# A change to a kernel

A Trainium2 kernel in raw Bass. Each change is traced through the code before it is run; then its result is given, and at the end why.

## The inputs

The reference program's inputs, by name, type and shape:

~~~text
x: float32 [4, 512, 128]
ctx_1024: float32 [4, 32, 128]
L0_attn_ln1_w: float32 [128]
L0_attn_ln2_w: float32 [128]
L0_attn_Wq: float32 [128, 128]
L0_attn_Wk: float32 [128, 128]
L0_attn_Wv: float32 [128, 128]
L0_attn_Wg: float32 [128, 128]
L0_attn_Wo: float32 [128, 128]
L0_attn_gamma: float32 [16]
L0_attn_gn_w: float32 [128]
L0_attn_gn_b: float32 [128]
L0_attn_gate_w: float32 [352, 128]
L0_attn_up_w: float32 [352, 128]
L0_attn_down_w: float32 [128, 352]
L0_xattn_W_q: float32 [128, 128]
L0_xattn_W_k: float32 [128, 128]
L0_xattn_W_v: float32 [128, 128]
L0_xattn_W_o: float32 [128, 128]
L0_ffn_Wr: float32 [128, 8]
L0_ffn_br: float32 [8]
L0_ffn_W1: float32 [8, 128, 512]
L0_ffn_b1: float32 [8, 512]
L0_ffn_W2: float32 [8, 512, 128]
L0_ffn_b2: float32 [8, 128]
L0_ffn_gamma: float32 [128]
L0_ffn_beta: float32 [128]
L0_ffn_token_mask: int32 [4, 256]
~~~

## The kernel

This version passes the check below. Parts that the changes do not touch are left out, as marked.

~~~python
from contextlib import ExitStack
import numpy as np
import concourse.bass as bass
from concourse import mybir
F32 = mybir.dt.float32
BF16 = mybir.dt.bfloat16
I32 = mybir.dt.int32
ALU = mybir.AluOpType
ACT = mybir.ActivationFunctionType
AX = mybir.AxisListType.X
P = 128
NB, T, D = 4, 512, 128
N = NB * T
NT = N // P
TB = T // P
H = 16
DH = D // H
HG = 4
# ... lines 19 to 24 stand in the diff
FB = FF // P
CAP = (N * 5 // 4 + NE - 1) // NE
CH = [128, 128, CAP - 256]
SLOT_A, SLOT_B = 32, CAP // 32
FAR = 4096
BITS = 30
ROUNDS = BITS // 2
PV = 32 + HJ
# ... lines 33 to 40 stand in the diff
    _at += _n
NCONST = _at
W1COLS = {n: (i * 128, 128) for i, n in enumerate(["q", "k", "v", "g", "o"])}
W2COLS = {}
_at = 0
for _name, _n in [("gate", INNER), ("up", INNER), ("down", 3 * 128), ("xq", 128), ("xk", 128), ("xv", 128),
                  ("xo", 128), ("ctx", NB * KC), ("ctxrep", NB * HJ * KC), ("router", NE)]:
    W2COLS[_name] = (_at, _n)
    _at += _n
# ... lines 50 to 60 stand in the diff
        jobs.append((key, sem, value))
    job(("ck",), "ck_ready", 1)
    for b in range(NB):
        job(("cv", b), "cv_ready", b + 1)
# ... lines 65 to 86 stand in the diff
        if b < NB:
            for m in range(3):
                job(("ga", b, m), "silu_ready", 3 * b + m + 1)
# ... lines 90 to 125 left out
def decoder_layer(nc, x, consts, bits, w1, w2, vecs, ew1, ew2, out):
    ctx = ExitStack()
    with ctx:
        def sb(name, shape, dt=F32):
            return ctx.enter_context(nc.sbuf_tensor(name, shape, dt))
        sems = {}
        def sem(name):
            if name not in sems:
                sems[name] = ctx.enter_context(nc.semaphore(name))
            return sems[name]
        ring = [ctx.enter_context(nc.psum_tensor(f"ring{i}", [P, 512], F32)) for i in range(6)]
        ybank = [ctx.enter_context(nc.psum_tensor(f"ybank{i}", [P, 512], F32)) for i in range(2)]
        jobs = plan_psum()
        seq = {key: n for n, (key, _, _) in enumerate(jobs)}
        def bank(key):
            return ring[seq[key] % 6]
        def room(pe, key):
            n = seq[key] - 6
            if n >= 0:
                pe.wait_ge(sem(jobs[n][1]), jobs[n][2])
        bank_full = [sem(f"bank_full{i}") for i in range(6)]
        def filled(eng, key):
            eng.wait_ge(bank_full[seq[key] % 6], seq[key] // 6 + 1)
# ... lines 149 to 151 left out
        Hb = sb("Hb", [P, NT, D])
        HT = sb("HT", [P, N])
        QT = sb("QT", [P, N])
        BIG = sb("BIG", [P, HJ * N])
# ... lines 156 to 168 stand in the diff
        W1 = sb("W1", [P, 5 * 128])
# ... lines 170 to 176 stand in the diff
        stats = sb("stats", [P, NT, 6])
        rstd = sb("rstd", [P, NT])
# ... lines 179 to 184 stand in the diff
        ATT = V
        X3 = GT[:].rearrange("p (t d) -> p t d", d=D)
        OT = M
# ... lines 188 to 194 left out
        def const(name, a=0, n=None):
            at, width = CONST[name]
            return C[:, at + a:at + a + (width if n is None else n)]
        def wa(name, a=0, n=None):
            at, width = W1COLS[name]
            return W1[:, at + a:at + a + (width if n is None else n)]
        def wb(name, a=0, n=None):
            at, width = W2COLS[name]
            return W2[:, at + a:at + a + (width if n is None else n)]
        def vec(name, a=0, n=None):
            at, width = VEC[name]
            return VC[:, at + a:at + a + (width if n is None else n)]
        def tiles(b):
            return slice(TB * b, TB * b + TB)
        def toks(b):
            return slice(T * b, T * b + T)
# ... lines 211 to 217 stand in the diff
        RB = PB[:, 0:2, :].rearrange("p s c -> p (s c)")
        logits = RB[:, 0:128].rearrange("p (t e) -> p t e", e=NE)
        rtmp = RB[:, 128:256].rearrange("p (t e) -> p t e", e=NE)
# ... lines 221 to 233 left out
        posT = PB[:, 3, 0:128]
        posI = PB[:, 3, 128:256].bitcast(I32)
        posA = PB[:, 3, 256:384]
# ... lines 237 to 243 stand in the diff
        key_te = PB[:, 4, 0:128].rearrange("p (t e) -> p t e", e=NE)
        X3F = V
        idx = sb("idx", [P, NE, 3], I32)
        XE = QT[:, 0:9 * (D + NE)].rearrange("p (s c d) -> p s c d", s=3, d=D + NE)
        XET = QT[:, 9 * (D + NE):9 * (D + NE) + 2 * CAP].rearrange("p (s c) -> p s c", s=2)
        H1A = [M[:, 0:FB * CAP].rearrange("p (f c) -> p f c", f=FB),
               QD[:, 0:FB * CAP].rearrange("p (f c) -> p f c", f=FB)]
# ... lines 251 to 256 stand in the diff
            sp.dma_start(C[:], consts).then_inc(sem("in_const"), 16)
            xv = x.rearrange("(t p) d -> p t d", p=P)
            for b in range(NB):
                sp.dma_start(X[:, tiles(b), :], xv[:, tiles(b), :]).then_inc(sem(f"in_x{b}"), 16)
                if b == 0:
                    sp.dma_start(VC[:], vecs).then_inc(sem("in_vec"), 16)
# ... lines 263 to 269 stand in the diff
                sp.wait_ge(sem("x3_ready"), b + 1)
                for dst in (rows[:, 0:D], acc):
                    sp.dma_start(dst.rearrange("(t p) d -> p t d", p=P)[:, tiles(b), :],
                                 X3[:, tiles(b), :]).then_inc(sem("x3_stored"), 16)
            sp.wait_ge(sem("gates_ready"), 1)
            sp.dma_start(rows[:, D:D + NE].rearrange("(t p) e -> p t e", p=P), key_te).then_inc(sem("x3_stored"), 16)
            sp.wait_ge(sem("added"), 16 * 3 * NE)
            for b in range(NB):
                sp.dma_start(AM[:, tiles(b), :], acc.rearrange("(t p) d -> p t d", p=P)[:, tiles(b), :]).then_inc(
                    sem(f"in_sum{b}"), 16)
            for b in range(NB):
                sp.wait_ge(sem("fin_ready"), b + 1)
                sp.dma_start(out.rearrange("(t p) d -> p t d", p=P)[:, tiles(b), :],
                             FIN[:, tiles(b), :]).then_inc(sem("stored"), 16)
# ... lines 284 to 314 stand in the diff
                nc.gpsimd.tensor_tensor(XX[:, tiles(b), :], X[:, tiles(b), :], X1[:, tiles(b), :],
                                        ALU.add).then_inc(sem("xx_ready"), 1)
            pool.wait_ge(sem("x3T_ready"), NB)
# ... lines 318 to 320 left out
            def gather(e):
# ... lines 322 to 324 left out
                for c in range(3):
                    nc.gpsimd.indirect_dma_start(
                        out=XE[0:CH[c], e % 3, c, :], out_offset=None, in_=rows,
                        in_offset=bass.IndirectOffsetOnAxis(ap=idx[0:CH[c], e, c:c + 1], axis=0),
                        bounds_check=N - 1, oob_is_err=False).then_inc(sem(f"gathered{e % 3}"), 16)
# ... lines 330 to 354 left out
        def _(pe):
            def transposes(key, src, n=TB):
                room(pe, key)
                for t in range(n):
                    last = nc.tensor.transpose(bank(key)[:, t * P:(t + 1) * P], src(t), const("ident"))
                last.then_inc(bank_full[seq[key] % 6], 1)
            def done(key, last):
                last.then_inc(bank_full[seq[key] % 6], 1)
# ... lines 363 to 374 left out
            def token_layout(key, b, w):
                room(pe, key)
                for t in range(TB):
                    s = TB * b + t
                    last = nc.tensor.matmul(bank(key)[:, t * D:(t + 1) * D], HT[:, s * P:(s + 1) * P], w,
# ... lines 380 to 386 left out
                token_layout(("kt", b), b, wa("k"))
                token_layout(("v", b), b, wa("v"))
            for b in range(NB):
# ... lines 390 to 448 stand in the diff
                    for t in range(TB):
                        last = nc.tensor.matmul(bank(key)[:, t * D:(t + 1) * D],
                                                YG[:, b % 2, t * P:(t + 1) * P], wa("o"), start=True, stop=True)
# ... lines 452 to 455 left out
            for b in range(NB + 1):
# ... lines 457 to 464 left out
                if b:
# ... lines 466 to 468 left out
                    for t in range(TB):
                        for m in range(3):
                            last = nc.tensor.matmul(bank(key)[:, t * D:(t + 1) * D],
# ... lines 472 to 484 left out
            for s in range(NT + 5):
# ... lines 486 to 494 left out
                if 3 <= s < NT + 3:
# ... lines 496 to 498 left out
                    for g in range(HG):
                        last = nc.tensor.matmul(bank(key)[:, g * PV:(g + 1) * PV],
# ... lines 501 to 507 left out
            for b in range(NB):
# ... lines 509 to 511 left out
                for t in range(TB):
                    s = TB * b + t
                    last = nc.tensor.matmul(bank(key)[:, t * D:(t + 1) * D], OT[:, s * P:(s + 1) * P], wb("xo"),
# ... lines 515 to 543 left out
            for g in range(NE // 2):
# ... lines 545 to 547 left out
                for e in (2 * g, 2 * g + 1):
                    o = bank(key)[0:SLOT_A, (e % 2) * SLOT_B:(e % 2 + 1) * SLOT_B]
                    for t in range(NT):
                        n = e * NT + t
                        nc.tensor.matmul(o, OA[:, n, :], OHI[:, n, :], start=(t == 0), stop=False)
                        last = nc.tensor.matmul(o, OA[:, n, :], OLO[:, n, :], start=False, stop=(t == NT - 1))
# ... lines 554 to 579 left out
        def _(act):
            chain = [0]
            def link(ins):
                chain[0] += 1
                ins.then_inc(sem("act_step"), 1)
                act.wait_ge(sem("act_step"), chain[0])
            def inv_sqrt(dst, tmp, src, name, scale, eps):
                link(nc.scalar.activation(tmp, src, ACT.Ln, bias=const(eps), scale=scale))
                nc.scalar.activation(dst, tmp, ACT.Exp, scale=-0.5).then_inc(sem(name), 1)
            act.preload_act_table_set("natural_log_exp_and_others")
# ... lines 590 to 608 stand in the diff
            for b in range(NB):
                filled(act, ("hT", b))
                nc.scalar.activation(HT[:, toks(b)], bank(("hT", b))[:], ACT.Copy,
# ... lines 612 to 625 stand in the diff
                if b >= 2:
                    act.wait_ge(sem("yg_ready"), b - 1)
                nc.scalar.activation(YN[:, b % 2, :], ybank[b % 2][:], ACT.Identity, bias=gs[:, b, 7:8],
                                     scale=gs[:, b, 6:7]).then_inc(sem("yn_ready"), 1)
# ... lines 630 to 632 left out
            for b in range(NB):
                filled(act, ("h2T", b))
                nc.scalar.activation(HT[:, toks(b)], bank(("h2T", b))[:], ACT.Copy,
                                     scale=vec("ln2")).then_inc(sem("h2T_ready"), 1)
# ... lines 637 to 677 left out
            for e in range(NE):
                for f in range(FB):
# ... lines 680 to 682 left out
                    nc.scalar.activation(H1A[e % 2][:, f, :], bank(("h1", e, f))[:, 0:CAP], ACT.Gelu,
                                         bias=vec("b1", e * FB + f, 1)).then_inc(sem("h1_ready"), 1)
            act.preload_act_table_set("natural_log_exp_and_others")
            def apply(b, dst, which, name):
                act.wait_ge(sem(f"{which}_shift"), b + 1)
                for t in range(TB * b, TB * b + TB):
                    last = nc.scalar.activation(dst[:, t, :], AM[:, t, :], ACT.Identity, bias=lnv[:, t:t + 1],
                                                scale=rstd[:, t:t + 1])
                last.then_inc(sem(name), 1)
# ... lines 692 to 701 left out
        def _(dve):
            chain = [0]
            def link(ins):
                chain[0] += 1
# ... lines 706 to 719 stand in the diff
                    sem(name), 1)
            for b in range(NB):
# ... lines 722 to 725 left out
            for b in range(NB):
                dve.wait_ge(sem("rms_rstd"), b + 1)
# ... lines 728 to 735 stand in the diff
                filled(dve, ("cv", b))
                tt(VX[:, b, :, 0:32].rearrange("p g (j e) -> p g j e", j=HJ),
                   bank(("cv", b))[:, 0:D].rearrange("p (g j e) -> p g j e", g=HG, j=HJ),
                   const("keyhead").unsqueeze(1).unsqueeze(3).to_broadcast([P, HG, HJ, DH]), ALU.mult).then_inc(
                       sem("cv_ready"), 1)
            nc.vector.tensor_copy(VX[:, :, :, 32:PV].rearrange("p b g j -> p (b g) j"),
# ... lines 742 to 806 stand in the diff
            for b in range(NB):
                dve.wait_ge(sem("x1_ready"), b + 1)
# ... lines 809 to 811 left out
            for b in range(NB):
                dve.wait_ge(sem("rms2_rstd"), b + 1)
                tt(Hb[:, tiles(b), :], X1[:, tiles(b), :], rstd[:, tiles(b)].unsqueeze(2).to_broadcast([P, TB, D]),
                   ALU.mult).then_inc(sem("h2_ready"), 1)
            def layer_stats(b, src, which):
                for t in range(TB * b, TB * b + TB):
                    last = nc.vector.bn_stats(stats[:, t, :], src[:, t, :])
                link(last)
                for t in range(TB * b, TB * b + TB):
                    last = nc.vector.bn_aggr(mv[:, t, :], stats[:, t, :])
                last.then_inc(sem(f"{which}_stats"), 1)
            def layer_apply(b, dst, src, which):
                dve.wait_ge(sem(f"{which}_rstd"), b + 1)
                dve.wait_ge(sem(f"{which}_stats"), b + 1)
                for t in range(TB * b, TB * b + TB):
                    last = ts(dst[:, t, :], src[:, t, :], mv[:, t, 0:1], rstd[:, t:t + 1], ALU.subtract, ALU.mult)
                return last
            def mlp_out(b):
                filled(dve, ("dn", b))
                dve.wait_ge(sem("xx_ready"), b + 1)
                tt(R[:, tiles(b), :], by_tile(bank(("dn", b))[:]), XX[:, tiles(b), :], ALU.add).then_inc(
# ... lines 833 to 835 left out
            for b in range(NB):
                for m in range(3):
# ... lines 838 to 842 left out
                    tt(A[0:MB[m], 3 * (b % 2) + m, :], bank(("up", b, m))[0:MB[m], :], SG[0:MB[m], n % 2, :],
                       ALU.mult).then_inc(sem("a_ready"), 1)
# ... lines 845 to 851 stand in the diff
                   CK[:, b * KC:(b + 1) * KC].unsqueeze(1).to_broadcast([P, H, KC]),
                   const("head").unsqueeze(2).to_broadcast([P, H, KC]), ALU.mult).then_inc(sem("kx_ready"), 1)
            for b in range(NB):
                layer_apply(b, X2, R, "ln1").then_inc(sem("x2_ready"), 1)
            def cross_out(s):
# ... lines 857 to 861 left out
                tt(ATT[:, s, :].rearrange("p (g j e) -> p g j e", g=HG, j=HJ),
                   pv[:, :, 0:32].rearrange("p g (j e) -> p g j e", j=HJ),
                   xden[:, s % 2, :].rearrange("p (g j) -> p g j", g=HG).unsqueeze(3).to_broadcast([P, HG, HJ, DH]),
                   ALU.mult).then_inc(sem("att_ready"), 1)
# ... lines 866 to 884 left out
                layer_apply(b, X3, R, "ln2").then_inc(sem("x3_ready"), 1)
            link(nc.vector.tensor_copy(onesb[:], const("same_expert")))
# ... lines 887 to 993 left out
            for b in range(NB + 2):
# ... lines 995 to 1004 left out
                if 1 <= b <= NB:
                    dve.wait_ge(sem("ln3_applied"), b)
                    tt(AM[:, tiles(b - 1), :], AM[:, tiles(b - 1), :],
                       vec("fg").unsqueeze(1).to_broadcast([P, TB, D]), ALU.mult).then_inc(sem("scaled_ready"), 1)
def constants():
    c = np.zeros((P, NCONST), np.float32)
    i, j = np.arange(P)[:, None], np.arange(P)[None, :]
    def put(name, value):
        at, n = CONST[name]
        c[:, at:at + n] = value
# ... lines 1015 to 1026 stand in the diff
    put("iota_a", np.arange(SLOT_A))
    put("iota_b", np.arange(SLOT_B))
    put("token_hi", P * np.arange(NT) - FAR)
# ... lines 1030 to 1039 left out
def kernel(**inputs):
# ... lines 1041 to 1043 left out
    def attn(n):
        return a["L0_attn_" + n]
# ... lines 1046 to 1052 left out
    w2 = np.concatenate([attn("gate_w").T, attn("up_w").T, down.reshape(P, -1)]
                        + [a["L0_xattn_W_" + n].T for n in "qkvo"]
                        + [ctx.reshape(D, -1), ctxrep.reshape(D, -1), a["L0_ffn_Wr"]], 1)
    def row(v):
# ... lines 1057 to 1062 stand in the diff
    ew2 = a["L0_ffn_W2"].reshape(NE, FB, P, D).transpose(2, 0, 1, 3)
    arrays = {"x_dram": a["x"].reshape(N, D), "const_dram": c, "bits_dram": bits, "w1_dram": w1, "w2_dram": w2,
              "vec_dram": vecs, "ew1_dram": ew1, "ew2_dram": ew2}
# ... lines 1066 to 1073 left out
~~~

## The check

Each version is built for the chip and then run in the instruction-level simulator with its race detector on. The run must end, and the outputs must be finite and agree with the reference within bounds. A version can fail by a data race, a semaphore race, a deadlock, NaN or inf, wrong values, a read of memory that it has not written, or a refusal by the build. The simulator fills memory that was never written with NaN and refuses most reads of bytes that still belong to an earlier tile.

## Change 1, to the kernel above

~~~diff
--- before.py
+++ after.py
@@ -19,6 +19,12 @@
 HJ = H // HG
 INNER = 352
 MB = [128, 128, 96]
+CS = 64
+TC = T // CS
+NPAIR = H // 2
+SC = 4
+NS = N // (CS * SC)
+SB = NS // NB
 KC = 32
 NE, TOPK = 8, 2
 FF = 512
@@ -33,8 +39,8 @@
 SCALE = float(DH) ** -0.5
 CONST = {}
 _at = 0
-for _name, _n in [("ident", 128), ("blockdiag", 128), ("headmean", 128), ("causal", 128), ("dist", 128),
-                  ("after", 128), ("same_expert", 128), ("earlier_tile", 128), ("left", 1), ("quad", HJ),
+for _name, _n in [("ident", 128), ("blockdiag", 128), ("headmean", 128), ("causal", CS), ("dist", CS),
+                  ("after", CS), ("same_expert", 128), ("earlier_tile", 128), ("left", 1), ("quad", HJ),
                   ("head", H), ("keyhead", HJ), ("iota_a", SLOT_A), ("iota_b", SLOT_B), ("token_hi", NT), ("token_lo", 1),
                   ("iota_e", NE), ("eps6", 1), ("eps5", 1), ("ones", 128)]:
     CONST[_name] = (_at, _n)
@@ -50,11 +56,18 @@
 NW2 = _at
 VEC = {}
 _at = 0
-for _name, _n in [("ln1", 1), ("ln2", 1), ("gnw", 1), ("gnb", 1), ("gamma_col", 1), ("gamma_row", H),
+for _name, _n in [("ln1", 1), ("ln2", 1), ("gnw", 1), ("gnb", 1), ("gamma_col", 1), ("gamma_row", H), ("gamma_pair", NPAIR),
                   ("br", NE), ("fg", D), ("fb", D), ("b1", NE * FB), ("b2", NE * D)]:
     VEC[_name] = (_at, _n)
     _at += _n
 NVEC = _at
+def states(u, half):
+    chunks = [SC * u + 2 * k + half for k in range(SC // 2)]
+    return [c for c in chunks if c % TC < TC - 1]
+def state_number(c):
+    return (TC - 1) * (c // TC) + c % TC
+def last_state(u, half):
+    return state_number(states(u, half)[-1])
 def plan_psum():
     jobs = []
     def job(key, sem, value):
@@ -65,22 +78,22 @@
     for b in range(NB):
         job(("hT", b), "hT_ready", b + 1)
     for b in range(NB):
-        job(("q", b), "q_ready", b + 1)
-        job(("k", b), "kexp_ready", b + 1)
+        job(("q", b), "qd_ready", b + 1)
+        job(("k", b), "klo_ready", b + 1)
         job(("kt", b), "kd_ready", b + 1)
-        job(("v", b), "v_ready", b + 1)
+        job(("v", b), "vlo_ready", b + 1)
     for b in range(NB):
         job(("g", b), "g_ready", b + 1)
-    for s in range(NT + 4):
-        if s < NT:
+    for u in range(NS + 4):
+        if u < NS:
             for g in range(HG):
-                job(("s", s, g), "p_ready", HG * s + g + 1)
-            if s % TB < TB - 1:
-                job(("kv", s), "state_ready", (TB - 1) * (s // TB) + s % TB + 1)
-        if s >= 5 and s % TB == 1:
-            job(("gn", s // TB - 1), "gn_var", s // TB)
-        if s >= 7 and s % TB == 3:
-            job(("o", s // TB - 1), "x1_ready", s // TB)
+                job(("s", u, g), "p_ready", HG * u + g + 1)
+            for half in range(2):
+                job(("kv", u, half), "raw_ready", last_state(u, half) + 1)
+        if u >= 3 and u % 2 == 1 and u < 3 + 2 * NB:
+            job(("gn", (u - 3) // 2), "gn_var", (u - 1) // 2)
+        if u >= 5 and u % 2 == 1:
+            job(("o", (u - 5) // 2), "x1_ready", (u - 3) // 2)
     for b in range(NB):
         job(("h2T", b), "h2T_ready", b + 1)
     for b in range(NB + 1):
@@ -156,13 +169,16 @@
         QD = sb("QD", [P, N])
         KD = sb("KD", [P, NT, D])
         V = sb("V", [P, NT, D])
-        VZ = sb("VZ", [P, 4, H * D])
+        VZB = sb("VZB", [P, 4 * 2 * N], BF16)[:]
+        VZ = VZB.bitcast(F32).rearrange("p (s c) -> p s c", s=4)
         GT = sb("GT", [P, N])
         M = sb("M", [P, H * P])
         X1 = sb("X1", [P, NT, D])
         PB = sb("PB", [P, 8, 512])
         SQ = sb("SQ", [P, 2, 512])
-        ST = sb("ST", [P, NB * (TB - 1), D])
+        SR = sb("SR", [P, 2, D])
+        SM = sb("SM", [P, 4, D])
+        P32 = sb("P32", [P, 3, 512])
         YN = sb("YN", [P, 2, 512])
         YG = sb("YG", [P, 2, 512])
         C = sb("C", [P, NCONST])
@@ -170,7 +186,7 @@
         W2 = sb("W2", [P, NW2])
         VC = sb("VC", [P, NVEC])
         BT = sb("BT", [P, 3 * ROUNDS], I32)
-        DQ = sb("DQ", [P, P])
+        DQ = sb("DQ", [P, CS])
         DK = sb("DK", [P, P])
         small = sb("small", [P, 256])
         mv = sb("mv", [P, NT, 2])
@@ -179,6 +195,14 @@
         lnv = sb("lnv", [P, NT])
         CK = sb("CK", [P, NB * KC])
         VX = sb("VX", [P, NB, HG, PV])
+        QP = QT[:].bitcast(BF16).rearrange("p (w n) -> p w n", w=2)
+        KE = BIG[:].bitcast(BF16).rearrange(
+            "p (w c j s) -> p w c j s", w=2, j=HJ, s=CS)
+        KP = YG[:].rearrange("p s c -> p (s c)").bitcast(BF16).rearrange("p (s w n) -> p s w n", s=2, w=2)
+        VP = Hb[:].rearrange("p t d -> p (t d)").bitcast(BF16).rearrange("p (w t d) -> p w t d", w=2, d=D)
+        PP = PB[:].rearrange("p s c -> p (s c)").bitcast(BF16).rearrange("p (w s c) -> p w s c", w=2, c=512)
+        VS = VZB.rearrange(
+            "p (u i w r d) -> p u i w r d", u=2, i=SC, w=2, r=NPAIR)
         R = QD[:].rearrange("p (t d) -> p t d", d=D)
         X2 = KD
         XX = VZ[:, 3, :].rearrange("p (t d) -> p t d", d=D)
@@ -211,7 +235,8 @@
         def by_tile(ap):
             return ap.rearrange("p (t d) -> p t d", d=D)
         e_row, lg_row = small[:, 0:H], small[:, 16:16 + H]
-        e_col, lg_col, g128 = small[:, 32:33], small[:, 33:34], small[:, 34:35]
+        e_col, lg_col, g64 = small[:, 32:33], small[:, 33:34], small[:, 34:35]
+        e_pair, lg_pair = small[:, 150:158], small[:, 158:166]
         gs = small[:, 36:68].rearrange("p (b c) -> p b c", b=NB)
         xmax = small[:, 80:112].rearrange("p (s h) -> p s h", s=2)
         xden = small[:, 112:144].rearrange("p (s h) -> p s h", s=2)
@@ -237,7 +262,6 @@
         posB = PB[:, 3, 384:512]
         onesb = sb("onesb", [P, P], BF16)
         cntb = sb("cntb", [P, 4], BF16)
-        VZB = VZ[:].rearrange("p s c -> p (s c)").bitcast(BF16)
         OA = VZB[:, 0:P * SLOT_A].rearrange("p (n a) -> p n a", a=SLOT_A)
         OB, OHI, OLO = [VZB[:, P * (SLOT_A + k * SLOT_B):P * (SLOT_A + (k + 1) * SLOT_B)].rearrange(
             "p (n b) -> p n b", b=SLOT_B) for k in range(3)]
@@ -251,6 +275,11 @@
         YE = PB[:, 5:7, :].rearrange("p s c -> p (s c)")[:, 0:6 * D].rearrange("p (s d) -> p s d", d=D)
         AM = KD
         FIN = HT[:].rearrange("p (t d) -> p t d", d=D)
+        def strips(u, half, part, head):
+            base = VS[CS * head:CS * head + CS, u % 2, half, part, 0, DH * head:DH * head + DH]
+            chunk = SC // 2 * 2 * NPAIR * D
+            return bass.AP(base.tensor, base.offset, [list(base.ap[0]), [chunk, SC // 2], [D + 2 * DH, NPAIR],
+                                                      [1, DH]])
         block = ctx.enter_context(nc.Block())
         @block.sync
         def _(sp):
@@ -263,7 +292,7 @@
                     sp.dma_start(W1[:], w1).then_inc(sem("in_w1"), 16)
             sp.dma_start(W2[:], w2).then_inc(sem("in_w2"), 16)
             sp.dma_start(BT[:], bits).then_inc(sem("in_bits"), 16)
-            sp.wait_ge(sem("av_done"), NT)
+            sp.wait_ge(sem("av_done"), NB * TC)
             sp.dma_start(EW1, ew1).then_inc(sem("in_ew"), 16)
             sp.dma_start(EW2, ew2).then_inc(sem("in_ew"), 16)
             for b in range(NB):
@@ -284,31 +313,38 @@
             sp.wait_ge(sem("stored"), 16 * NB)
         @block.gpsimd
         def _(pool):
-            nc.gpsimd.memset(VZ[:], 0.0).then_inc(sem("vz_zero"), 1)
+            nc.gpsimd.memset(VZ, 0.0).then_inc(sem("vz_zero"), 1)
             pool.wait_ge(sem("vz_zero"), 1)
-            def q_decay(b):
-                pool.wait_ge(sem("q_ready"), b + 1)
-                pool.wait_ge(sem("dq_ready"), 1)
-                nc.gpsimd.tensor_tensor(by_tile(QD[:, toks(b)]), by_tile(QT[:, toks(b)]),
-                                        DQ[:].unsqueeze(1).to_broadcast([P, TB, P]), ALU.mult).then_inc(
-                                            sem("qd_ready"), 1)
-            def spread_v(s):
-                pool.wait_ge(sem("v_ready"), s // TB + 1)
-                if s >= 4:
-                    pool.wait_ge(sem("av_done"), s - 3)
-                if s >= 4:
-                    pool.wait_ge(sem("vz_ready"), s - 3)
-                dst = VZ[:, s % 4, 0:H * D].rearrange("p (h c) -> p h c", h=H)
-                strip = bass.AP(dst.tensor, dst.offset, [list(dst.ap[0]), [D + DH, H], [1, DH]])
-                nc.gpsimd.tensor_copy(strip, V[:, s, :].rearrange("p (h e) -> p h e", h=H)).then_inc(
-                    sem("vz_ready"), 1)
-            for b in range(NB):
-                q_decay(b)
-                if b == 0:
-                    for s in range(4):
-                        spread_v(s)
-            for s in range(4, NT):
-                spread_v(s)
+            def spread_v(u):
+                pool.wait_ge(sem("vlo_ready"), u // SB + 1)
+                if u >= 2:
+                    pool.wait_ge(sem("av_done"), SC * (u - 1))
+                    pool.wait_ge(sem("vz_ready"), 8 * (u - 1))
+                for part in range(2):
+                    for half in range(2):
+                        for head in range(2):
+                            src = VP[CS * half:CS * half + CS, part, 2 * u:2 * u + 2, :].rearrange(
+                                "p t (r a e) -> p t r a e", a=2, e=DH)[:, :, :, head, :]
+                            nc.gpsimd.tensor_copy(strips(u, half, part, head), src).then_inc(sem("vz_ready"), 1)
+                            pool.wait_ge(sem("vz_ready"), 8 * u + 4 * part + 2 * half + head + 1)
+            def mask_state(c):
+                n = state_number(c)
+                pool.wait_ge(sem("raw_ready"), n + 1)
+                if c > 2:
+                    pool.wait_ge(sem("av_done"), c - 2)
+                if n:
+                    pool.wait_ge(sem("state_ready"), n)
+                nc.gpsimd.tensor_tensor(SM[:, c % 4, :], SR[:, c % 2, :], const("blockdiag"), ALU.mult).then_inc(
+                    sem("state_ready"), 1)
+            spread_v(0)
+            for u in range(NS):
+                if u + 1 < NS and u < 1:
+                    spread_v(u + 1)
+                for c in range(SC * u, SC * u + SC):
+                    if c % TC < TC - 1:
+                        mask_state(c)
+                if u >= 1 and u + 1 < NS:
+                    spread_v(u + 1)
             for b in range(NB):
                 pool.wait_ge(sem("x1_ready"), b + 1)
                 pool.wait_ge(sem("h2_ready"), b + 1)
@@ -390,59 +426,70 @@
                 key = ("g", b)
                 room(pe, key)
                 done(key, nc.tensor.matmul(bank(key)[:], wa("g"), HT[:, toks(b)], start=True, stop=True))
-            def scores(s):
-                pe.wait_ge(sem("kexp_ready"), s // TB + 1)
-                pe.wait_ge(sem("q_ready"), s // TB + 1)
+            PARTS = ((0, 0), (0, 1), (1, 0))
+            def scores(u):
+                pe.wait_ge(sem("kexp_ready"), u // SB + 1)
+                pe.wait_ge(sem("qd_ready"), u // SB + 1)
                 for g in range(HG):
-                    key = ("s", s, g)
+                    key = ("s", u, g)
                     room(pe, key)
-                    q = slice(32 * g, 32 * g + 32)
-                    for j in range(HJ):
-                        last = nc.tensor.matmul(bank(key)[:, j * P:(j + 1) * P],
-                                                BIG[q, j * N + s * P:j * N + (s + 1) * P],
-                                                QT[q, s * P:(s + 1) * P], start=True, stop=True)
+                    rows32 = slice(32 * g, 32 * g + 32)
+                    for i in range(SC):
+                        at = slice(CS * (SC * u + i), CS * (SC * u + i + 1))
+                        for r in range(2):
+                            for wk, wq in PARTS:
+                                last = nc.tensor.matmul(bank(key)[:, (2 * i + r) * CS:(2 * i + r + 1) * CS],
+                                                        KE[rows32, wk, SC * u + i, 2 * r:2 * r + 2, :].rearrange(
+                                                            "p j s -> p (j s)"),
+                                                        QP[rows32, wq, at], start=(wk == wq == 0), stop=(wk == 1))
                     done(key, last)
-            def chunk_state(s):
-                key = ("kv", s)
-                pe.wait_ge(sem("kd_ready"), s // TB + 1)
-                pe.wait_ge(sem("v_ready"), s // TB + 1)
-                room(pe, key)
-                done(key, nc.tensor.matmul(bank(key)[:, 0:D], KD[:, s, :], V[:, s, :], start=True, stop=True))
-            def retained(s):
-                b, c = s // TB, s % TB
-                if c == 0 and b >= 2:
+            def chunk_states(u):
+                pe.wait_ge(sem("kd_ready"), u // SB + 1)
+                pe.wait_ge(sem("v_ready"), u // SB + 1)
+                for half in range(2):
+                    key = ("kv", u, half)
+                    room(pe, key)
+                    here = slice(CS * half, CS * half + CS)
+                    for k, c in enumerate(states(u, half)):
+                        last = nc.tensor.matmul(bank(key)[:, k * D:(k + 1) * D], KD[here, c // 2, :],
+                                                V[here, c // 2, :], start=True, stop=True)
+                    done(key, last)
+            def retained(c):
+                b, u, i = c // TC, c // SC, c % SC
+                if c % TC == 0 and b >= 2:
                     pe.wait_ge(sem("yn_ready"), b - 1)
-                y = ybank[b % 2][:, c * P:(c + 1) * P]
-                if c:
-                    pe.wait_ge(sem("state_ready"), (TB - 1) * b + c)
-                    pe.wait_ge(sem("qd_ready"), b + 1)
-                    nc.tensor.matmul(y, ST[:, (TB - 1) * b + c - 1, :], QD[:, s * P:(s + 1) * P],
-                                     start=True, stop=False)
-                pe.wait_ge(sem("vz_ready"), s + 1)
-                for g in range(HG):
-                    pe.wait_ge(sem("p_ready"), HG * s + g + 1)
-                    for j in range(HJ):
-                        h = HJ * g + j
-                        last = nc.tensor.matmul(y, VZ[:, s % 4, h * D:(h + 1) * D],
-                                                PB[:, HG * (s % 2) + g, j * P:(j + 1) * P],
-                                                start=(c == 0 and h == 0), stop=(h == H - 1))
+                y = ybank[b % 2][:, (c % TC) * CS:(c % TC + 1) * CS]
+                if c % TC:
+                    pe.wait_ge(sem("state_ready"), state_number(c - 1) + 1)
+                    nc.tensor.matmul(y, SM[:, (c - 1) % 4, :], QD[:, c * CS:(c + 1) * CS], start=True, stop=False)
+                pe.wait_ge(sem("vz_ready"), 8 * (u + 1))
+                for r in range(NPAIR):
+                    g = r // 2
+                    if i == 0 and r % 2 == 0:
+                        pe.wait_ge(sem("plo_ready"), HG * u + g + 1)
+                    for wv, wp in PARTS:
+                        at = (2 * i + r % 2) * CS
+                        last = nc.tensor.matmul(y, VS[:, u % 2, i, wv, r, :],
+                                                PP[:, wp, HG * (u % 2) + g, at:at + CS],
+                                                start=(c % TC == 0 and r == wv == wp == 0),
+                                                stop=(r == NPAIR - 1 and wv == 1))
                 last.then_inc(sem("av_done"), 1)
-            for s in range(NT + 4):
-                if s < NT:
-                    scores(s)
-                    if s % TB < TB - 1:
-                        chunk_state(s)
-                if 1 <= s <= NT:
-                    retained(s - 1)
-                if s >= 5 and s % TB == 1:
-                    b = s // TB - 1
+            for u in range(NS + 4):
+                if u < NS:
+                    scores(u)
+                    chunk_states(u)
+                if 1 <= u <= NS:
+                    for c in range(SC * (u - 1), SC * u):
+                        retained(c)
+                if u >= 3 and u % 2 == 1 and u < 3 + 2 * NB:
+                    b = (u - 3) // 2
                     key = ("gn", b)
                     room(pe, key)
                     pe.wait_ge(sem("gn_part"), b + 1)
                     done(key, nc.tensor.matmul(bank(key)[:, 0:2], const("headmean"), gs[:, b, 0:2],
                                                start=True, stop=True))
-                if s >= 7 and s % TB == 3:
-                    b = s // TB - 1
+                if u >= 5 and u % 2 == 1:
+                    b = (u - 5) // 2
                     key = ("o", b)
                     room(pe, key)
                     pe.wait_ge(sem("yg_ready"), b + 1)
@@ -590,19 +637,21 @@
             act.wait_ge(sem("in_const"), 16)
             act.wait_ge(sem("in_vec"), 16)
             nc.scalar.activation(e_row, vec("gamma_row"), ACT.Exp, scale=-1.0).then_inc(sem("e_ready"), 1)
+            nc.scalar.activation(e_pair, vec("gamma_pair"), ACT.Exp, scale=-1.0).then_inc(sem("e_ready"), 1)
             nc.scalar.activation(e_col, vec("gamma_col"), ACT.Exp, scale=-1.0).then_inc(sem("e_ready"), 1)
-            act.wait_ge(sem("e1_ready"), 2)
+            act.wait_ge(sem("e1_ready"), 3)
+            link(nc.scalar.activation(lg_pair, e_pair, ACT.Ln))
             link(nc.scalar.activation(lg_row, e_row, ACT.Ln))
             link(nc.scalar.activation(lg_col, e_col, ACT.Ln))
             link(nc.scalar.mul(small[:, 144:145], lg_col, -1.0))
-            nc.scalar.activation(g128, lg_col, ACT.Exp, scale=-float(P)).then_inc(sem("g128_ready"), 1)
+            nc.scalar.activation(g64, lg_col, ACT.Exp, scale=-float(CS)).then_inc(sem("g64_ready"), 1)
             nc.scalar.activation(DQ[:], const("after"), ACT.Exp, scale=small[:, 144:145]).then_inc(sem("dq_ready"), 1)
             link(nc.scalar.mul(small[:, 145:146], const("left"), -1.0))
             nc.scalar.activation(DK[:].rearrange("p (h d) -> p h d", h=H),
                                  lg_row.unsqueeze(2).to_broadcast([P, H, DH]), ACT.Exp,
                                  scale=small[:, 145:146]).then_inc(sem("dk_ready"), 1)
             act.wait_ge(sem("logmask_ready"), 1)
-            nc.scalar.activation(M[:], M[:], ACT.Exp, scale=-1.0).then_inc(sem("mask_exp"), 1)
+            nc.scalar.activation(M[:, 0:512], M[:, 0:512], ACT.Exp, scale=-1.0).then_inc(sem("mask_exp"), 1)
             for b in range(NB):
                 act.wait_ge(sem("rms_sum"), b + 1)
                 inv_sqrt(rstd[:, tiles(b)], lnv[:, tiles(b)], mv[:, tiles(b), 0], "rms_rstd", 1.0 / D, "eps6")
@@ -612,14 +661,30 @@
                                      scale=vec("ln1")).then_inc(sem("hT_ready"), 1)
             for b in range(NB):
                 filled(act, ("q", b))
-                nc.scalar.copy(QT[:, toks(b)], bank(("q", b))[:]).then_inc(sem("q_ready"), 1)
+                nc.scalar.copy(QP[:, 0, toks(b)], bank(("q", b))[:]).then_inc(sem("q_ready"), 1)
+                filled(act, ("k", b))
+                if b >= 2:
+                    act.wait_ge(sem("kexp_ready"), b - 1)
+                nc.scalar.copy(KP[:, b % 2, 0, :], bank(("k", b))[:]).then_inc(sem("k_ready"), 1)
                 filled(act, ("v", b))
+                nc.scalar.copy(VP[:, 0, tiles(b), :], by_tile(bank(("v", b))[:])).then_inc(sem("vhi_ready"), 1)
                 nc.scalar.copy(V[:, tiles(b), :], by_tile(bank(("v", b))[:])).then_inc(sem("v_ready"), 1)
             for b in range(NB):
                 filled(act, ("g", b))
                 nc.scalar.activation(GT[:, toks(b)], bank(("g", b))[:], ACT.Sigmoid).then_inc(sem("g_ready"), 1)
             act.preload_act_table_set("natural_log_exp_and_others")
-            for b in range(NB):
+            for u in range(NS + 4):
+                for g in range(HG) if u < NS else []:
+                    n = HG * u + g
+                    act.wait_ge(sem("p_ready"), n + 1)
+                    if u >= 2:
+                        act.wait_ge(sem("av_done"), SC * (u - 1))
+                    nc.scalar.copy(PP[:, 0, n % 8, :], P32[:, n % 3, :]).then_inc(sem("phi_ready"), 1)
+                if u < 3 or u % 2 == 0:
+                    continue
+                b = (u - 3) // 2
+                if b >= NB:
+                    continue
                 act.wait_ge(sem("gn_var"), b + 1)
                 inv_sqrt(gs[:, b, 5:6], gs[:, b, 4:5], gs[:, b, 3:4], "gn_rstd", -1.0, "eps5")
                 act.wait_ge(sem("gn_affine"), b + 1)
@@ -706,14 +771,17 @@
                 ins.then_inc(sem("dve_step"), 1)
                 dve.wait_ge(sem("dve_step"), chain[0])
             tt, ts, stt = nc.vector.tensor_tensor, nc.vector.tensor_scalar, nc.vector.scalar_tensor_tensor
-            dve.wait_ge(sem("e_ready"), 2)
+            dve.wait_ge(sem("e_ready"), 3)
+            link(ts(e_pair, e_pair, 1e19, None, ALU.min))
+            ts(e_pair, e_pair, 1.0, None, ALU.add).then_inc(sem("e1_ready"), 1)
             link(ts(e_row, e_row, 1e19, None, ALU.min))
             ts(e_row, e_row, 1.0, None, ALU.add).then_inc(sem("e1_ready"), 1)
             link(ts(e_col, e_col, 1e19, None, ALU.min))
             ts(e_col, e_col, 1.0, None, ALU.add).then_inc(sem("e1_ready"), 1)
-            dve.wait_ge(sem("g128_ready"), 1)
-            tt(M[:].rearrange("p (h t) -> p h t", h=H), const("dist").unsqueeze(1).to_broadcast([P, H, P]),
-               lg_row.unsqueeze(2).to_broadcast([P, H, P]), ALU.mult).then_inc(sem("logmask_ready"), 1)
+            dve.wait_ge(sem("g64_ready"), 1)
+            mask = M[:, 0:512].rearrange("p (r t) -> p r t", r=NPAIR)
+            tt(mask, const("dist").unsqueeze(1).to_broadcast([P, NPAIR, CS]),
+               lg_pair.unsqueeze(2).to_broadcast([P, NPAIR, CS]), ALU.mult).then_inc(sem("logmask_ready"), 1)
             def sum_squares(b, src, name):
                 link(tt(by_tile(SQ[:, b % 2, :]), src[:, tiles(b), :], src[:, tiles(b), :], ALU.mult))
                 nc.vector.tensor_reduce(mv[:, tiles(b), 0], by_tile(SQ[:, b % 2, :]), AX, ALU.add).then_inc(
@@ -728,8 +796,8 @@
                 tt(Hb[:, tiles(b), :], X[:, tiles(b), :], rstd[:, tiles(b)].unsqueeze(2).to_broadcast([P, TB, D]),
                    ALU.mult).then_inc(sem("h_ready"), 1)
             dve.wait_ge(sem("mask_exp"), 1)
-            tt(M[:].rearrange("p (h t) -> p h t", h=H), M[:].rearrange("p (h t) -> p h t", h=H),
-               const("causal").unsqueeze(1).to_broadcast([P, H, P]), ALU.mult).then_inc(sem("mask_ready"), 1)
+            tt(mask, mask, const("causal").unsqueeze(1).to_broadcast([P, NPAIR, CS]), ALU.mult).then_inc(
+                sem("mask_ready"), 1)
             filled(dve, ("ck",))
             nc.vector.tensor_copy(CK[:], bank(("ck",))[:, 0:NB * KC]).then_inc(sem("ck_ready"), 1)
             for b in range(NB):
@@ -742,65 +810,96 @@
                                   const("keyhead").unsqueeze(1).to_broadcast([P, NB * HG, HJ])).then_inc(
                                       sem("vx_ready"), 1)
             for b in range(NB):
-                filled(dve, ("k", b))
-                tt(BIG[:].rearrange("p (j n) -> p j n", j=HJ)[:, :, toks(b)],
-                   bank(("k", b))[:].unsqueeze(1).to_broadcast([P, HJ, T]),
-                   const("quad").unsqueeze(2).to_broadcast([P, HJ, T]), ALU.mult).then_inc(sem("kexp_ready"), 1)
+                filled(dve, ("q", b))
+                dve.wait_ge(sem("q_ready"), b + 1)
+                tt(QP[:, 1, toks(b)], bank(("q", b))[:], QP[:, 0, toks(b)], ALU.subtract).then_inc(sem("qlo_ready"), 1)
+                dve.wait_ge(sem("dq_ready"), 1)
+                tt(QD[:, toks(b)].rearrange("p (c t) -> p c t", t=CS),
+                   bank(("q", b))[:].rearrange("p (c t) -> p c t", t=CS),
+                   DQ[:].unsqueeze(1).to_broadcast([P, TC, CS]), ALU.mult).then_inc(sem("qd_ready"), 1)
+                dve.wait_ge(sem("k_ready"), b + 1)
+                if b >= 2:
+                    dve.wait_ge(sem("kexp_ready"), b - 1)
+                tt(KP[:, b % 2, 1, :], bank(("k", b))[:], KP[:, b % 2, 0, :], ALU.subtract).then_inc(
+                    sem("klo_ready"), 1)
                 filled(dve, ("kt", b))
                 dve.wait_ge(sem("dk_ready"), 1)
                 tt(KD[:, tiles(b), :], by_tile(bank(("kt", b))[:]), DK[:].unsqueeze(1).to_broadcast([P, TB, D]),
                    ALU.mult).then_inc(sem("kd_ready"), 1)
+                dve.wait_ge(sem("klo_ready"), b + 1)
+                for w in range(2):
+                    for j in range(HJ):
+                        last = ts(KE[:, w, TC * b:TC * b + TC, j, :],
+                                  KP[:, b % 2, w, :].rearrange("p (c s) -> p c s", s=CS), const("quad", j, 1), None, ALU.mult)
+                last.then_inc(sem("kexp_ready"), 1)
+                filled(dve, ("v", b))
+                dve.wait_ge(sem("v_ready"), b + 1)
+                tt(VP[:, 1, tiles(b), :], by_tile(bank(("v", b))[:]), VP[:, 0, tiles(b), :], ALU.subtract).then_inc(
+                    sem("vlo_ready"), 1)
             dve.wait_ge(sem("mask_ready"), 1)
-            for s in range(NT + 4):
-                gb = s // TB - 1
-                if s >= 5 and s % TB == 1:
-                    b = gb
-                    dve.wait_ge(sem("av_done"), TB * (b + 1))
+            def score_rest(n):
+                dve.wait_ge(sem("phi_ready"), n + 1)
+                tt(PP[:, 1, n % 8, :], P32[:, n % 3, :], PP[:, 0, n % 8, :], ALU.subtract).then_inc(
+                    sem("plo_ready"), 1)
+            for u in range(NS + 4):
+                if u >= 3 and u % 2 == 1 and u < 3 + 2 * NB:
+                    b = (u - 3) // 2
+                    dve.wait_ge(sem("av_done"), TC * (b + 1))
                     link(nc.vector.bn_stats(stats[:, b, :], ybank[b % 2][:]))
                     link(nc.vector.bn_aggr(gs[:, b, 0:2], stats[:, b, :]))
                     stt(gs[:, b, 1:2], gs[:, b, 0:1], gs[:, b, 0:1], gs[:, b, 1:2], ALU.mult, ALU.add).then_inc(
                         sem("gn_part"), 1)
-                if s >= 6 and s % TB == 2:
-                    b = gb
+                if u >= 4 and u % 2 == 0:
+                    b = (u - 4) // 2
                     dve.wait_ge(sem("gn_rstd"), b + 1)
                     link(tt(gs[:, b, 6:7], gs[:, b, 5:6], vec("gnw"), ALU.mult))
                     link(stt(gs[:, b, 7:8], gs[:, b, 2:3], gs[:, b, 6:7], vec("gnb"), ALU.mult, ALU.subtract))
                     ts(gs[:, b, 7:8], gs[:, b, 7:8], -1.0, None, ALU.mult).then_inc(sem("gn_affine"), 1)
-                if s < NT:
+                if u < NS:
                     for g in range(HG):
-                        filled(dve, ("s", s, g))
-                        if s >= 2 and g == 0:
-                            dve.wait_ge(sem("av_done"), s - 1)
-                            dve.wait_ge(sem("p_ready"), HG * (s - 1))
-                        tt(PB[:, HG * (s % 2) + g, :], bank(("s", s, g))[:], M[:, g * 512:(g + 1) * 512],
-                           ALU.mult).then_inc(sem("p_ready"), 1)
-                    c = s % TB
-                    if c < TB - 1:
-                        n = (TB - 1) * (s // TB) + c
-                        filled(dve, ("kv", s))
-                        if c == 0:
-                            tt(ST[:, n, :], bank(("kv", s))[:, 0:D], const("blockdiag"), ALU.mult).then_inc(
-                                sem("state_ready"), 1)
+                        n = HG * u + g
+                        filled(dve, ("s", u, g))
+                        if n >= 3:
+                            dve.wait_ge(sem("plo_ready"), n - 2)
+                        tt(P32[:, n % 3, :].rearrange("p (i c) -> p i c", i=SC),
+                           bank(("s", u, g))[:].rearrange("p (i c) -> p i c", i=SC),
+                           M[:, g * P:(g + 1) * P].unsqueeze(1).to_broadcast([P, SC, P]), ALU.mult).then_inc(
+                               sem("p_ready"), 1)
+                        if n:
+                            score_rest(n - 1)
+                    for c in range(SC * u, SC * u + SC):
+                        if c % TC == TC - 1:
+                            continue
+                        n = state_number(c)
+                        half = c % 2
+                        filled(dve, ("kv", u, half))
+                        if n >= 2:
+                            dve.wait_ge(sem("state_ready"), n - 1)
+                        k = states(u, half).index(c)
+                        kv = bank(("kv", u, half))[:, k * D:(k + 1) * D]
+                        if c % TC == 0:
+                            nc.vector.tensor_copy(SR[:, c % 2, :], kv).then_inc(sem("raw_ready"), 1)
                         else:
-                            dve.wait_ge(sem("state_ready"), n)
-                            link(tt(SQ[:, 0, 0:D], bank(("kv", s))[:, 0:D], const("blockdiag"), ALU.mult))
-                            stt(ST[:, n, :], ST[:, n - 1, :], g128, SQ[:, 0, 0:D], ALU.mult, ALU.add).then_inc(
-                                sem("state_ready"), 1)
-                if s >= 5 and s % TB == 1:
-                    b = gb
+                            dve.wait_ge(sem("raw_ready"), n)
+                            stt(SR[:, c % 2, :], SR[:, (c - 1) % 2, :], g64, kv, ALU.mult, ALU.add).then_inc(
+                                sem("raw_ready"), 1)
+                if u == NS:
+                    score_rest(HG * NS - 1)
+                if u >= 3 and u % 2 == 1 and u < 3 + 2 * NB:
+                    b = (u - 3) // 2
                     filled(dve, ("gn", b))
                     link(nc.vector.tensor_copy(gs[:, b, 2:4], bank(("gn", b))[:, 0:2]))
                     stt(gs[:, b, 3:4], gs[:, b, 2:3], gs[:, b, 2:3], gs[:, b, 3:4], ALU.mult,
                         ALU.subtract).then_inc(sem("gn_var"), 1)
-                if s >= 6 and s % TB == 2:
-                    b = gb
+                if u >= 4 and u % 2 == 0:
+                    b = (u - 4) // 2
                     dve.wait_ge(sem("yn_ready"), b + 1)
                     dve.wait_ge(sem("g_ready"), b + 1)
                     if b >= 2:
                         filled(dve, ("o", b - 2))
                     tt(YG[:, b % 2, :], YN[:, b % 2, :], GT[:, toks(b)], ALU.mult).then_inc(sem("yg_ready"), 1)
-                if s >= 7 and s % TB == 3:
-                    b = gb
+                if u >= 5 and u % 2 == 1:
+                    b = (u - 5) // 2
                     filled(dve, ("o", b))
                     tt(X1[:, tiles(b), :], by_tile(bank(("o", b))[:]), X[:, tiles(b), :], ALU.add).then_inc(
                         sem("x1_ready"), 1)
@@ -845,7 +944,7 @@
                 if b:
                     mlp_out(b - 1)
             mlp_out(NB - 1)
-            dve.wait_ge(sem("av_done"), NT)
+            dve.wait_ge(sem("av_done"), NB * TC)
             dve.wait_ge(sem("ck_ready"), 1)
             for b in range(NB):
                 tt(KX[:, b, :].rearrange("p (h k) -> p h k", h=H),
@@ -1015,12 +1114,13 @@
     put("ident", i == j)
     put("blockdiag", i // DH == j // DH)
     put("headmean", (i // DH == j // DH) / DH)
-    put("causal", j >= i)
-    put("dist", np.maximum(j - i, 0))
-    put("after", j + 1)
+    jc = np.arange(CS)[None, :]
+    put("causal", jc >= i % CS)
+    put("dist", np.maximum(jc - i % CS, 0))
+    put("after", jc + 1)
     put("same_expert", i // NT == j // NT)
     put("earlier_tile", (i // NT == j // NT) & (i % NT < j % NT))
-    put("left", P - 1 - i)
+    put("left", CS - 1 - i % CS)
     put("quad", (i % 32) // DH == np.arange(HJ))
     put("head", i // DH == np.arange(H))
     put("keyhead", i // KC == np.arange(HJ))
@@ -1057,6 +1157,7 @@
         return np.broadcast_to(v.reshape(1, -1), (P, v.size))
     vecs = np.concatenate([attn("ln1_w")[:, None], attn("ln2_w")[:, None], attn("gn_w")[:, None],
                            attn("gn_b")[:, None], np.repeat(attn("gamma"), DH)[:, None], row(attn("gamma")),
+                           attn("gamma").reshape(NPAIR, 2).T.repeat(CS, 0),
                            row(a["L0_ffn_br"]), row(a["L0_ffn_gamma"]), row(a["L0_ffn_beta"]),
                            a["L0_ffn_b1"].reshape(NE * FB, P).T, row(a["L0_ffn_b2"])], 1)
     ew1 = a["L0_ffn_W1"].transpose(1, 0, 2)
~~~

### Trace

1. Hunks in order.
- Constants: CS=64, TC=8, NPAIR=8, SC=4, NS=8, SB=2; `causal`/`dist`/`after` shrink to 64 columns; `gamma_pair` is added.
- `plan_psum`: jobs per unit u (four `s`, two `kv`), new release semaphores, `gn`/`o` rescheduled.
- SBUF: ST goes; SR (2 slots), SM (4), P32 (3) come; bf16 views QP (over QT), KE (BIG), KP (YG), VP (Hb), PP (PB), VS (VZB).
- `small` columns 150:166; `strips`; sync wait becomes `NB * TC`.
- Pool: `spread_v`, `mask_state`; `q_decay` goes.
- PE: `scores`, `chunk_states`, `retained`.
- ACT: pair decay, high parts QP/KP/VP, PP high part.
- DVE: low parts, KE, QD, P32, PP low part, the SR recurrence; `av_done` count.
- Host constants and vector.

2. Shapes. BIG is 8192 fp32, so 16384 bf16 = 2·32·4·64 for KE. QT gives 4096 = 2·2048. PB gives 2·8·512. YG gives 2·2·512. VZB is 16384 = 2·4·2·8·128. All close. In `strips`, i steps by 2·8·128=2048, so two chunks are 4096, which is `chunk`; pair stride 128+16 lands head 2r+a on columns 16r+8a. The source tile 2u+k at partitions 64·half is chunk 4u+2k+half. Closed. Its output starts at partition 64·head against input 64·half; the Trainium skill does not state a rule against that for GpSimd, so it stays a small doubt.

3. Space, in bytes per partition. X, Hb, HT, QT, QD, KD, V, GT, M, X1: 81920. BIG and VZB: 65536. PB 16384, SQ 4096, SR 1024, SM 2048, P32 6144, YN and YG 8192: 185344 so far. C 1054·4=4216, W1 2560, W2 8992, VC 1349·4=5396, BT 180, DQ 256, DK 512, small 1024: 208480. mv 128, stats 384, rstd and lnv 128, CK 512, VX 2304, onesb 256, cntb 8, idx 96: 212296. The limit that the Trainium skill's SBUF page gives is about 208 KiB = 212992. It fits by a few hundred bytes if the omitted lines declare nothing beyond X (assumed 8192 here); this is tight, not refuted.

4. Mask numbers. `e_ready` gets 3 increments, DVE waits 3; `e1_ready` gets 3, ACT waits 3. `lg_pair` is linked before `g64_ready`, which DVE awaits. `gamma_pair` row i holds gamma[2r + i//64], matching (j s) output partitions of KE. `M[:, g*P:(g+1)*P]` is pairs 2g, 2g+1, broadcast over 4 chunks. Values agree.

5. Input loop. q: ACT `q_ready`, then DVE qlo and QD, release `qd_ready`. k: `k_ready`, then `klo_ready`. v: `vhi_ready`, `v_ready`, then `vlo_ready`. Each bank's last reader gives the release. KP slot b%2: ACT at b=2 waits `kexp_ready` 1, after both reads. VP over Hb: ACT writes after the v matmul, which PE runs after the hT transposes; the h2 write comes after `av_done` 32 and hence all 64 `vz_ready`. Closed.

6. PSUM flags. In `scores`, each 64-column group starts at (0,0) and ends at (1,0) before the next start, and the start clears bits, not data. Different row tiles g use different banks; `kv` halves too. In `retained`, the SM matmul starts, or r=0 starts at c%8=0. Closed.

7. PP and P32. P32[n%3] waits `plo_ready` n-2, so the n-3 rest is finished, and that rest waited for ACT's read. PP[n%8] at u=2 waits `av_done` 4, which covers all of unit 0; PE had waited `plo_ready`, so DVE's older read is ordered too. n=31's rest runs at u=8. Closed.

8. Deadlock. At u=0 DVE c=3 (n=3) needs `state_ready` 2, given by masks 0 and 1 with no `av_done` wait. mask 3 needs `av_done` 1: PE reaches retained(0) after `chunk_states(1)`, whose room needs raw 4, already possible. At u=2, c=10 (n=9) needs `state_ready` 8, mask of c=8, `av_done` 6; retained(5) needs only unit 1's parts, and `score_rest(7)` was at n=8. At u=3 DVE waits `av_done` 8; retained(7) needs `state_ready` 7, mask 6, `av_done` 4. At u=8 `gn_rstd` 3 comes from ACT's u=7. No cycle.

9. SM slots. mask c overwrites SM[c%4], whose chunk c-4 is read by retained(c-3), count c-2: `pool.wait_ge(sem("av_done"), c - 2)`. c=8 waits 6 for slot 0, holding c=4. Closed, across skipped c=7 as well.

10. SR slots. DVE writes `SR[:, c % 2, :]`; Pool reads the same slot in `mask_state(c)`. The guard is `dve.wait_ge(sem("state_ready"), n - 1)`, so masks 0 to n-2 are done. Slots go by c while the guard goes by n. Within a batch they step together: c=4 (n=4) waits 3, masks 0 to 2, covering c=2. Does the skip at c=7 break this? `if c % TC == TC - 1: continue` skips c=7, so c=6 (n=6) uses SR[0] and the very next state c=8, n=7·1+0=7, uses SR[0] again. The wait is `state_ready` 6: masks n=0..5. The mask of c=6, which brings the count to 7 and reads SR[0], is not covered.

11. Does another path order it? At c=8 the branch is `nc.vector.tensor_copy(SR[:, c % 2, :], kv)`, with no other SR wait. `filled(kv,2,0)` comes from PE at u=2 before retained(4..7); PE had by then waited at most `state_ready` 3, for retained(3). `phi_ready` up to 11 carries ACT's `av_done` 4, again only retained(3). DVE's first wait for `av_done` 8, which would carry `state_ready` 7 through retained(7), is at u=3, one unit later. Pool's mask of c=6 itself waits `av_done` 4, so it runs near this time. Nothing orders Pool's read before DVE's overwrite.

12. The same gap recurs: c=16 (n=14) waits 13 while the mask of c=14 gives 14, with `av_done` only 12 reached; c=24 likewise.

13. Rest. `mask_state` reads C and SR in SBUF, legal for GpSimd. VS slots wait `av_done` 4(u-1). EW loads wait 32. Closed.

14. Weighing: the missing order on SR[0] between Pool's read at c=6 and DVE's write at c=8 holds on every schedule as a lack of ordering, though the values might survive by timing. The detector should report it. The lesser doubts are space and the Pool partition shift. Forecast: a data race on SR at the batch boundary.

Verdict before the run: it fails with a data race (chance of passing: 7 in 100).

### Result

The version failed with a data race.

~~~text
RaceCondition: Single-core race (core 0)
WRITE(SR) without proper synchronization with prior op READ(SR) which is Pool instruction #29, but this WRITE is only synchronized with Pool instructions through #28.
Prior Instruction I-153 :  PL TensorTensor wait:S[state_ready]>=6 out=[dt.float32@SM_set+256:[[512, 128], [1, 128]]] in=[dt.float32@SR_set:[[256, 128], [1, 128]], dt.float32@C_set+128:[[1054, 128], [1, 128]]] op=AluOpType.mult  update:S[state_ready]++1
Current Instruction I-4381 : DVE TensorCopy wait:S[state_ready]>=6 out=[dt.float32@SR_set:[[256, 128], [1, 128]]] in=[dt.float32@ring3_set:[[512, 128], [1, 128]]]  update:S[raw_ready]++1
~~~

## Trying a fix

Steps 10 to 12 found it: Pool #29 is the mask of c=6, which reads `SR[:, 0, :]` and waits `state_ready` 6. DVE I-4381 is the copy of c=8, n=7, into that slot, also waiting 6. It must wait 7; likewise 14 and 21 at c=16 and c=24.

~~~diff
--- before.py
+++ after.py
@@ -875,5 +875,5 @@
                         filled(dve, ("kv", u, half))
                         if n >= 2:
-                            dve.wait_ge(sem("state_ready"), n - 1)
+                            dve.wait_ge(sem("state_ready"), n if c % TC == 0 else n - 1)
                         k = states(u, half).index(c)
                         kv = bank(("kv", u, half))[:, k * D:(k + 1) * D]
~~~

At c=8, 16 and 24 DVE now waits for masks through c=6, 14 and 22, which themselves wait for the last recurrence. The new deadlock risk looks closed: those masks need `av_done` 4, 12 and 20, and PE reaches these counts before `scores` of units 2, 4 and 6. No storage is added. A race or value error in later stages could have been hidden, but the traced guards hold, so a pass is likelier. Chance of passing: 77 in 100.

The patched version passed the check.

The run confirms that the patched version passes, with no deadlock; it was not run on a chip. The patch cures the race: the wait for `n` at c=8, 16 and 24 adds just the mask that was missing. It gives up one overlap, since DVE's copy can no longer run while the previous batch's last mask is outstanding. No other place to mend shows in the printed lines. The run did not test the three boundaries apart.

## Why change 1 failed

The rule comes from the code: a count protects a slot only if reaching it means that the slot's last reader has finished, whether that reader is counted itself or is ordered before something counted. Inside a batch `n - 1` does so, because n and c advance together; across a skipped chunk it does not. Before the change, `ST[:, n, :]` gave every state its own place and DVE did the masking, so there was no slot to reuse.

A chip is exposed too. The Trainium skill's overview says engines run in parallel and unsynced access to the same memory is a real hazard. Pool could mask chunk 8's state into the slot that `retained(7)` reads (not run).

The trace in hindsight. Steps 10 and 11 decided it, and the printed waits match them. Step 12's repeats recount too: c=16 is n=14 and waited for 13, while the mask of c=14 gives 14. The patched version waits for that mask, and at c=24 for the mask of c=22.

Step 3 assumed X, declared in left-out lines; its few hundred spare bytes fit a build that reached the simulator. Step 2's shift between partition halves stands in the patched version, so the simulator accepts it; that does not settle the chip.

To carry over. When a change rotates buffers by one index and guards reuse by a count over another, check the first reuse after a skipped index, where the two stop moving together.
